# A change to a kernel

A Trainium2 kernel in raw Bass. Each change is traced through the code before it is run; then its result is given, and at the end why.

## The inputs

From the reference program:

~~~python
kernel_name = 'mk_decoder_postln_d1_seqx_r4_ef8fb2'
~~~

The reference program's inputs, by name, type and shape:

~~~text
x: float32 [16, 256, 256]
ctx_1024: float32 [16, 77, 256]
L0_attn_in_w: float32 [512, 256]
L0_attn_in_b: float32 [512]
L0_attn_conv_w: float32 [512, 1, 4]
L0_attn_conv_b: float32 [512]
L0_attn_xp_w: float32 [32, 512]
L0_attn_xp_b: float32 [32]
L0_attn_out_w: float32 [256, 16]
L0_attn_out_b: float32 [256]
L0_xattn_gamma_media: float32 [256]
L0_xattn_beta_media: float32 [256]
L0_xattn_gamma_lat: float32 [256]
L0_xattn_beta_lat: float32 [256]
L0_xattn_Wq: float32 [256, 1024]
L0_xattn_bq: float32 [1024]
L0_xattn_Wkv: float32 [256, 2048]
L0_xattn_bkv: float32 [2048]
L0_xattn_Wo: float32 [1024, 256]
L0_xattn_bo: float32 [256]
L0_ffn_expert_embeddings: float32 [8, 256]
L0_ffn_first_linear: float32 [8, 512, 256]
L0_ffn_second_linear: float32 [8, 256, 512]
~~~

## The kernel

This version passes the check below. Parts that the changes do not touch are left out, as marked.

~~~python
from contextlib import ExitStack
import concourse.bass as bass
from concourse import mybir
ACT = mybir.ActivationFunctionType
ALU = mybir.AluOpType
AX = mybir.AxisListType
F32 = mybir.dt.float32
F32R = mybir.dt.float32r
BF16 = mybir.dt.bfloat16
U32 = mybir.dt.uint32
H = 8
E = 8
NC = 77
NK = 333
NP = 334
# ... lines 16 to 33 stand in the diff
           "vector": dict(tensor=256, scalar=128, vector=127, gpsimd=155, sync=100),
           "gpsimd": dict(tensor=200, scalar=110, vector=58, gpsimd=88, sync=100),
           "sync": dict(tensor=100, scalar=100, vector=100, gpsimd=100, sync=100)}
    WAIT = dict(tensor=RANK["wt"], vector=RANK["wv"], scalar=RANK["ws"], gpsimd=RANK["wg"], sync=0.0)
    def __init__(self, nc, sem):
        self.nc = nc
        self.sem = sem
        self.ops = {}
        self.turns = {}
# ... lines 43 to 49 stand in the diff
    def order(self):
        for o in self.ops.values():
# ... lines 52 to 61 stand in the diff
        cand = {g: [] for g in engines}
        free = {g: 0.0 for g in engines}
        queue = {g: [] for g in engines}
        for n, o in self.ops.items():
            if not left[n]:
                ready[n] = 0.0
                cand[o["engine"]].append(n)
        todo = len(self.ops)
        while todo:
            best = None
            for g in engines:
                if cand[g]:
                    s = max(free[g], min(ready[n] for n in cand[g]))
                    if best is None or s < best[0]:
                        best = (s, g)
            assert best is not None, [n for n in left if left[n]][:20]
            s, g = best
            near = s + self.WAIT[g]
            n = min((n for n in cand[g] if ready[n] <= near), key=lambda n: (self.ops[n]["rank"], ready[n]))
            s = max(s, ready[n])
            cand[g].remove(n)
            o = self.ops[n]
            free[g] = s + o["cost"]
            end[n] = free[g]
            if o["slot"]:
                moved = max(moved, free[g] + 700.0) + o["move"]
                end[n] = moved + 1100.0
            queue[g].append(o)
            todo -= 1
            for m in after.get(n, ()):
# ... lines 92 to 98 stand in the diff
        return queue
    def emit(self):
        queue = self.order()
        wanted = {w for o in self.ops.values() for w in o["waits"]}
        count, mark = {}, {}
        for g, ops in queue.items():
            for o in ops:
                if o["slot"]:
                    count[o["slot"]] = count.get(o["slot"], 0) + 16
                    mark[o["name"]] = (o["slot"], count[o["slot"]])
                elif o["name"] in wanted:
                    count[g] = count.get(g, 0) + 1
                    mark[o["name"]] = (g, count[g])
        sems = {s: self.sem("s_" + s) for s in count}
        def run(g):
            def body(eng):
                seen = {}
                for o in queue.get(g, ()):
                    need = {}
                    for w in o["waits"]:
                        s, v = mark[w]
                        need[s] = max(v, need.get(s, 0))
                    for s, v in need.items():
                        if seen.get(s, 0) < v:
                            eng.wait_ge(sems[s], v)
                            seen[s] = v
                    last = o["issue"](eng)
                    if o["name"] in mark:
                        last.then_inc(sems[mark[o["name"]][0]], 16 if o["slot"] else 1)
            return body
        with self.nc.Block() as block:
            block.sync(run("sync"))
            block.tensor(run("tensor"))
            block.scalar(run("scalar"))
            block.vector(run("vector"))
            block.gpsimd(run("gpsimd"))
def decoder_layer(nc, x, xT, ctx_in, cols, consts, in_w, xp_w, out_w, Wq, Wkv, Wo, bo, w1, w2, out):
    NT = x.shape[0]
    RK = RANK
# ... lines 138 to 147 stand in the diff
        P = Program(nc, sem)
        op, dma = P.op, P.dma
        class Arena:
            def __init__(self, name, size, dt):
                self.t = es.enter_context(nc.sbuf_tensor(name, [128, size], dt))
                self.size, self.at = size, 0
            def take(self, *shape, at=None):
                n = 1
                for d in shape:
                    n *= d
                if at is None:
                    at = self.at
                    self.at += n
                    assert self.at <= self.size, (self.at, self.size)
                v = self.t[:, at:at + n]
                if len(shape) == 2:
                    v = v.rearrange("p (a b) -> p a b", a=shape[0])
                if len(shape) == 3:
                    v = v.rearrange("p (a b c) -> p a b c", a=shape[0], b=shape[1])
                return v
        R = Arena("R", 37200, F32R)
        F = Arena("F", 14700, F32)
        WQ = [R.take(2, 1024) for _ in range(2)]
        r_wkv = R.at
        WKV = [R.take(2, 2048) for _ in range(2)]
        r_wo = R.at
        WO = [R.take(8, 256) for _ in range(2)]
        r_s1 = R.at
        INW = [R.take(2, 512) for _ in range(2)]
        XPW = [R.take(4, 80) for _ in range(2)]
        OW = R.take(256)
# ... lines 179 to 196 stand in the diff
        HXB = F.take(1)
        MH = F.take(4)
        RUN = F.take(E)
        BO = F.take(256)
        f_s1 = F.at
        XTR = [F.take(2, 256) for _ in range(2)]
# ... lines 203 to 209 left out
        f_z1 = F.at
# ... lines 211 to 213 left out
        CZ = F.take(256)
        CTX = F.take(2, NC)
        f_x1b = F.at
        X1B = [F.take(2, 256) for _ in range(3)]
        f_pm = F.at
        PM = [F.take(2, NP) for _ in range(2)]
# ... lines 220 to 225 stand in the diff
        IF = F.take(2, 2)
        DW = F.take(2, 4)
        GT = F.take(2)
        OH = F.take(2, 2, 8)
        V8 = F.take(2, 8)
        G8 = F.take(2, 8)
        PR = F.take(2, 2, 8)
        SL = F.take(2, 2)
        NM = F.take(2, 2)
        RS = F.take(2, 2)
        stats = {}
        for k in ("a", "c", "d"):
# ... lines 238 to 255 stand in the diff
        PS = es.enter_context(nc.psum_tensor("PS", [128, 8 * 512], F32))
        bank = lambda k: PS[:, 512 * k:512 * (k + 1)]
        SA = [bank(0), bank(1)]
        PT = PS[:, 1024:1024 + 768]
        PO = PS[:, 1024 + 768:2048]
        PW = bank(4)
        D0, D1, D2 = bank(5), bank(6), bank(7)
        ident = KO[:, K_ID:K_ID + 128]
        pre = lambda i, name, *a: name.format(*a) if i >= 0 else None
        tc = lambda n: 65 + 1.04 * n
        ac = lambda n: 94 + 0.833 * n
        pc = lambda n: 150 + 2.1 * n
        def hi_lo(tag, raw, hi, lo, n, waits, rank, scale=1.0, free=(), lo_on="vector", rows=slice(0, 128)):
            op("scalar", tag + ".h", [*waits, *free], ac(n), rank,
               lambda e: e.activation(hi, raw, ACT.Copy, scale=scale))
            if lo_on == "gpsimd":
                op("gpsimd", tag + ".l", [tag + ".h", *waits, *free], pc(n), rank,
                   lambda e: e.tensor_tensor(lo, raw, hi.bitcast(F32), ALU.subtract))
                return
            op("vector", tag + ".l", [tag + ".h", *waits, *free], tc(n), rank,
               lambda e: e.scalar_tensor_tensor(lo, raw, scale, hi.bitcast(F32), ALU.mult, ALU.subtract))
        def split3(e, dst, w, xr, first, last):
            for n, (i, j) in enumerate(((0, 0), (0, 1), (1, 0))):
                r = e.matmul(dst, w[i], xr[j], start=first and n == 0, stop=last and n == 2,
                             skip_group_check=True)
            return r
        dma("sync", "ld.cols", [], "ld.cols", -98, lambda e: e.dma_start(CO, cols), kb=37)
        dma("sync", "ld.consts", [], "ld.consts", -96, lambda e: e.dma_start(KO, consts), kb=147)
        dma("sync", "ld.bo", [], "ld.bo", -50, lambda e: e.dma_start(BO, bo.partition_broadcast(128)), kb=128)
        raw_in = [
            ("wq0", Wq[:, :, 0:512], lambda W: W[:, :, 0:512], WQ, SCALE, 2, -5.9, 1, "vector"),
            ("wk0", Wkv[:, :, 0:512], lambda W: W[:, :, 0:512], WKV, 1.0, 2, -5.8, 2, "gpsimd"),
            ("wv0", Wkv[:, :, 1024:1536], lambda W: W[:, :, 1024:1536], WKV, 1.0, 2, -5.7, 0, "gpsimd"),
            ("wq1", Wq[:, :, 512:1024], lambda W: W[:, :, 512:1024], WQ, SCALE, 2, -5.2, 0, "vector"),
            ("wo0", Wo[:, 0:4, :], lambda W: W[:, 0:4, :], WO, 1.0, 4, -5.5, 1, "gpsimd"),
            ("wk1", Wkv[:, :, 512:1024], lambda W: W[:, :, 512:1024], WKV, 1.0, 2, -5, 1, "gpsimd"),
            ("wv1", Wkv[:, :, 1536:2048], lambda W: W[:, :, 1536:2048], WKV, 1.0, 2, -4.5, 0, "gpsimd"),
            ("wo1", Wo[:, 4:8, :], lambda W: W[:, 4:8, :], WO, 1.0, 4, -4.4, 1, "gpsimd"),
        ]
        for j in range(2):
            st = STG[0][:, 512 * j:512 * j + 512].rearrange("p (a b) -> p a b", a=2)
            c = slice(256 * j, 256 * j + 256)
            dma("sync", f"ld.inw{j}", [], f"ld.inw{j}", -100 + 1.5 * j,
                lambda e, st=st, c=c: e.dma_start(st, in_w[:, :, c]))
            hi_lo(f"inw{j}", st, INW[0][:, :, c], INW[1][:, :, c], 512, [f"ld.inw{j}"], -100 + 2.5 * j)
        stage_user = {0: "inw1"}
        for tag, src, view, W, scale, a, rank, n, lo_on in raw_in:
            st = STG[n].rearrange("p (a b) -> p a b", a=a)
# ... lines 304 to 307 left out
            dma("sync", "ld." + tag, before, f"ld.stg{n}", rank - 60,
                lambda e, st=st, src=src: e.dma_start(st, src), kb=512)
            hi_lo(tag, st, view(W[0]), view(W[1]), 1024, ["ld." + tag], rank, scale, lo_on=lo_on)
        STG_FREE = ["wv1.l", "wo1.l"]
        XPR = F.take(4, 32, at=f_y2)
        OWR = F.take(256, at=f_y2 + 128)
        dma("sync", "ld.xpw", [], "ld.xpw", -85, lambda e: e.dma_start(XPR, xp_w), kb=64)
        for k in range(3):
            n = 16 if k == 1 else 17
            dma("sync", f"ld.ow{k}", [], "ld.ow", -70,
                lambda e, k=k, n=n: e.dma_start(OWR[32 * k:32 * k + n, :], out_w[0:n, :]), kb=17)
        for k in range(2):
# ... lines 320 to 323 left out
            for s in range(2):
                op("gpsimd", f"kv.z{k}{s}", [], 100, -50,
                   lambda e, k=k, s=s: e.memset(KV[s][k][:, :, NK:NP].bitcast(F32), 0.0))
        for g in range(2):
            hi_lo(f"xpw{g}", XPR[:, :, 16 * g:16 * g + 16], XPW[0][:, :, 32 * g:32 * g + 16],
                  XPW[1][:, :, 32 * g:32 * g + 16], 64, ["ld.xpw", "xpw.z0", "xpw.z1"], -80, 0.5)
        op("gpsimd", "ow.z", [], 300, -70, lambda e: e.memset(OW[0:96, :].bitcast(F32), 0.0))
        op("gpsimd", "ys.z", [], 300, -70, lambda e: e.memset(YS[0:96, :].bitcast(F32), 1.0))
        for k, n in ((0, 17), (1, 16), (2, 17)):
            r = slice(32 * k, 32 * k + n)
            op("scalar", f"ow{k}", ["ld.ow2", "ow.z"], 370, -60,
               lambda e, r=r: e.activation(OW[r, :], OWR[r, :], ACT.Copy))
        op("vector", "ow.l", ["ow2"], 335, -60,
           lambda e: e.tensor_tensor(OW[64:81, :], OWR[64:81, :], OW[64:81, :].bitcast(F32), ALU.subtract))
        XPW_OK = ["xpw0.l", "xpw1.l", "xpw.s0", "xpw.s1"]
        OW_OK = ["ow0", "ow1", "ow.l", "ys.z"]
        op("gpsimd", "es.z", [], 100, -40, lambda e: e.memset(ES.bitcast(F32), 0.0))
        CE = CO[:, C_E:C_E + 16].rearrange("p (a b) -> p a b", a=2)
        hi_lo("es", CE, ES[:, :, 0:8], ES[:, :, 32:40], 16, ["ld.cols", "es.z"], -30)
        op("gpsimd", "hp.z", [], 100, -95, lambda e: e.memset(HP[:, :, 0:3], 0.0))
        op("gpsimd", "mh", [], 100, -90, lambda e: e.memset(MH, -0.5))
        op("gpsimd", "run.z", [], 100, -50, lambda e: e.memset(RUN, 0.0))
        op("gpsimd", "init.z", [], 900, -30, lambda e: e.memset(INIT_ALL, 0.0))
        op("vector", "bqs", ["ld.cols"], 80, -50,
           lambda e: e.tensor_scalar(BQS, CO[:, C_BQ:C_BQ + H], SCALE, None, ALU.mult))
        op("vector", "hxb", ["ld.cols"], 80, -80,
           lambda e: e.tensor_scalar(HXB, CO[:, C_XPB:C_XPB + 1], 0.5, None, ALU.mult))
        op("vector", "tri", ["ld.consts"], 100, -40,
# ... lines 352 to 363 stand in the diff
            st, mv, rs, nr = stats[kind]
            r = slice(0, rows)
            ag = list(again)
            for t in range(tiles):
                op("vector", f"{tag}.s{t}", [*waits, *ag], 345, rank,
                   lambda e, t=t: e.bn_stats(st[r, t, :], src(t)))
                op("vector", f"{tag}.m{t}", [f"{tag}.s{t}", *ag], 80, rank,
                   lambda e, t=t: e.bn_aggr(mv[r, t, :], st[r, t, :]))
            op("vector", f"{tag}.v", [f"{tag}.m{t}" for t in range(tiles)] + ag, 80, rank,
               lambda e: e.tensor_scalar(rs[r, 0:tiles], mv[r, 0:tiles, 1], EPS, None, ALU.add))
            op("gpsimd", f"{tag}.r", [f"{tag}.v", "mh"], 640, rank,
               lambda e: e.tensor_tensor(rs[r, 0:tiles], rs[r, 0:tiles], MH[r, 0:tiles], ALU.pow))
            if "scalar" in on[0:tiles]:
                op("vector", f"{tag}.n", [f"{tag}.r", *ag], 80, rank,
                   lambda e: e.scalar_tensor_tensor(nr[r, 0:tiles], mv[r, 0:tiles, 0], -1.0, rs[r, 0:tiles],
                                                    ALU.mult, ALU.mult))
            for t in range(tiles):
                if on[t] == "scalar":
                    op("scalar", f"{tag}.a{t}", [f"{tag}.n", *free], 409, rank,
                       lambda e, t=t: e.activation(dst(t), src(t), ACT.Identity, bias=nr[r, t:t + 1],
                                                   scale=rs[r, t:t + 1]))
                    continue
                op("vector", f"{tag}.a{t}", [f"{tag}.r", *free], 330, rank,
                   lambda e, t=t: e.tensor_scalar(dst(t), src(t), mv[r, t, 0:1], rs[r, t:t + 1],
                                                  ALU.subtract, ALU.mult))
            return [f"{tag}.a{t}" for t in range(tiles)]
        d2_order, d2_end = [], {}
        def d2(name, ends):
            d2_end[name] = ends
        for k in range(0, NB + 1):
            n, r = k + 1, k - 1
            if n < NB:
                d2_order += [f"cT{n}", f"in{n}.0", f"in{n}.1"]
            if r >= 0:
                d2_order += [f"rT{r}", f"lg{r}", f"lgT{r}"]
            if n < NB:
                d2_order += [f"xp{n}"]
            if r >= 0:
                d2_order += [f"cum{r}"]
            if n < NB:
                d2_order += [f"out{n}", f"zT{n}"]
# ... lines 405 to 408 left out
        def stage1(b):
# ... lines 410 to 422 left out
            hi_lo(f"xl{b}", XTR[s], XS[0], XS[1], 512, [f"ld.xt{b}"], rk(0), free=[pre(p, "in{}.1", p)],
                  lo_on=aside("xl"))
# ... lines 425 to 456 left out
            for k, (m0, m1) in enumerate(parts):
# ... lines 458 to 463 left out
                hi_lo(f"gs{b}.{k}", TH[:, ms, :], GS[0][:, ms, :], GS[1][:, ms, :], n, [f"g{b}.{k}"], rk(0.45),
                      free=[pre(p, "xp{}", p)], lo_on=aside("gs"))
            def xp(e):
# ... lines 467 to 501 left out
            st, mv, rs, nr = stats["a"]
# ... lines 503 to 555 left out
            n3 = norm(f"nc{b}", "c", lambda t: CR[0:NC, :], lambda t: CZ[0:NC, :], [f"ld.c{b}"], rk(0),
                      free=[pre(p, "cT{}", p)], again=[pre(p, "nc{}.a0", p)], rows=NC, tiles=1)
# ... lines 558 to 571 left out
        def head(b, h):
            i = 8 * b + h
            s, s2, half = b % 2, i % 2, h // 4
            kv = KV[s]
# ... lines 576 to 584 left out
            first = i % 2 == 0
# ... lines 586 to 680 left out
        def route(b):
            s, p = b % 2, b - 1
            X = X2E[s]
            rk = lambda f: 8 * b + RK["rt"] + RK["rtx"] * f
            free = [pre(b - 2, "st{}", b - 2)] + [pre(b - 2, "sc{}.{}", b - 2, k) for k in range(4)]
            if b < 2:
                free = [INIT_OK]
# ... lines 688 to 691 left out
            n4 = norm(f"n4{b}", "d", lambda t: Y2[:, t, :], lambda t: X[:, t, 0:256], [f"y2{b}"], rk(0),
                      free=free, again=[pre(p, "n4{}.a0", p), pre(p, "n4{}.a1", p)])
# ... lines 694 to 724 left out
            v = lambda name, waits, issue, f=0.4, cost=90: op("vector", f"{name}{b}", waits, cost, rk(f), issue)
            n = lambda name: f"{name}{b}"
            o = lambda name: pre(p, "{}{}", name, p)
            iota = KO[:, K_IOTA:K_IOTA + 8]
            D2l = D2[:, 0:80].rearrange("p (a b) -> p a b", a=2)
            v("l7", [n("lgT"), o("ix0."), o("ix1.")], lambda e: e.tensor_copy(LG, D2l[:, :, 0:8]))
            v("l8", [n("l7")], lambda e: e.tensor_tensor(LG, LG, D2l[:, :, 32:40], ALU.add))
            for t in range(2):
                v(f"mx{t}.", [n("l8"), o("d")], lambda e, t=t: e.max(M8[:, t, :], LG[:, t, :]))
                v(f"ix{t}.", [n(f"mx{t}."), o("if")], lambda e, t=t: e.max_index(I8[:, t, :], M8[:, t, :], LG[:, t, :]))
            v("if", [n("ix0."), n("ix1."), o("oh1.1.")], lambda e: e.tensor_copy(IF, I8[:, :, 0:2]))
            v("d", [n("mx0."), n("mx1."), o("e")],
              lambda e: e.tensor_tensor(DW[:, :, 0], M8[:, :, 1], M8[:, :, 0], ALU.subtract))
            op("scalar", n("e"), [n("d"), o("w2"), o("dn")], 95, rk(0.4),
               lambda e: e.activation(DW[:, :, 1], DW[:, :, 0], ACT.Exp))
            v("dn", [n("e"), o("w1")], lambda e: e.tensor_scalar(DW[:, :, 0], DW[:, :, 1], 1.0, None, ALU.add))
            v("w1", [n("dn"), o("w81.")], lambda e: e.reciprocal(DW[:, :, 2], DW[:, :, 0]))
            v("w2", [n("w1"), o("w81.")], lambda e: e.tensor_tensor(DW[:, :, 3], DW[:, :, 1], DW[:, :, 2], ALU.mult))
            v("gt", [n("e"), o("oh0.1."), o("oh1.1.")],
              lambda e: e.tensor_scalar(GT, DW[:, :, 1], 0.0, None, ALU.is_gt))
            for t in range(2):
                v(f"oh{t}.0.", [n("if"), o("pr0.")],
                  lambda e, t=t: e.tensor_scalar(OH[:, 0, t, :], iota, IF[:, t, 0:1], None, ALU.is_equal))
                v(f"oh{t}.1.", [n("if"), n("gt"), o("pr1.")],
                  lambda e, t=t: e.tensor_scalar(OH[:, 1, t, :], iota, IF[:, t, 1:2], GT[:, t:t + 1],
                                                 ALU.is_equal, ALU.mult))
            ohs = [n(f"oh{t}.{j}.") for t in range(2) for j in range(2)]
            v("ob", [*ohs, o("cum")], lambda e: e.tensor_tensor(OHB[:, :, :], OH[:, 0], OH[:, 1], ALU.add))
            for t in range(2):
                w8 = X[:, t, 257:265]
                v(f"wa{t}.", [n(f"oh{t}.0."), n("w1"), *free],
                  lambda e, t=t, w8=w8: e.tensor_scalar(w8, OH[:, 0, t, :], DW[:, t, 2:3], None, ALU.mult))
                v(f"w8{t}.", [n(f"wa{t}."), n(f"oh{t}.1."), n("w2")],
                  lambda e, t=t, w8=w8: e.scalar_tensor_tensor(w8, OH[:, 1, t, :], DW[:, t, 3:4], w8,
                                                               ALU.mult, ALU.add))
            def cum(e):
                m = lambda dst, w, t, a, z: e.matmul(D2[:, 8 * dst:8 * dst + 8], w[:, :], OHB[:, t, :], start=a,
                                                     stop=z, skip_group_check=True)
                m(0, TRI, 0, True, True)
                m(1, ONE, 0, False, False)
                m(1, TRI, 1, False, True)
# ... lines 766 to 772 stand in the diff
            v("run", [n("pos")], lambda e: e.tensor_tensor(RUN, RUN, D2[:, 16:24], ALU.add), 0.5)
# ... lines 774 to 780 stand in the diff
            v("sl", [n("pr0."), n("pr1."), o("sx")],
              lambda e: e.tensor_reduce(SL.rearrange("p a b -> p (a b)"), PR.rearrange("p a b c -> p (a b) c"),
                                        AX.X, ALU.add), 0.5)
            old = [pre(b - 2, "sc{}.{}", b - 2, k) for k in range(4)]
            v("sx", [n("sl"), *old], lambda e: e.tensor_scalar(
                IX[:, s, :], SL.rearrange("p a b -> p (a b)"), FAR, FAR, ALU.mult, ALU.add), 0.5)
            for k in range(4):
# ... lines 788 to 877 stand in the diff
                    op("vector", f"f.s{k}", [f"ld.a{n}"], 345, rk + n,
                       lambda e, n=n, t=t, k=k: e.bn_stats(st[:, k, :], AC[n][:, t, :]))
                    op("vector", f"f.m{k}", [f"f.s{k}"], 80, rk + n,
                       lambda e, k=k: e.bn_aggr(mv[:, k, :], st[:, k, :]))
                c = slice(2 * n, 2 * n + 2)
                op("vector", f"f.v{n}", [f"f.m{2 * n + t}" for t in range(2)], 80, rk + n,
                   lambda e, c=c: e.tensor_scalar(rs[:, c], mv[:, c, 1], EPS, None, ALU.add))
                op("gpsimd", f"f.r{n}", [f"f.v{n}", "mh"], 640, rk + n,
                   lambda e, c=c: e.tensor_tensor(rs[:, c], rs[:, c], MH[:, 0:2], ALU.pow))
                op("vector", f"f.n{n}", [f"f.r{n}"], 80, rk + n,
                   lambda e, c=c: e.scalar_tensor_tensor(nr[:, c], mv[:, c, 0], -1.0, rs[:, c], ALU.mult, ALU.mult))
                for t in range(2):
                    k = 2 * n + t
                    g = on[k % 4]
                    a = AC[n][:, t, :]
                    if g == "scalar":
                        f = lambda e, a=a, k=k: e.activation(a, a, ACT.Identity, bias=nr[:, k:k + 1],
                                                             scale=rs[:, k:k + 1])
                    else:
                        f = lambda e, a=a, k=k: e.tensor_scalar(a, a, rs[:, k:k + 1], nr[:, k:k + 1],
                                                                ALU.mult, ALU.add)
                    op(g, f"f.o{k}", [f"f.n{n}"], 490, rk + n, f)
                dma("sync", f"st.o{n}", [f"f.o{2 * n + t}" for t in range(2)], "st.o", rk + n,
                    lambda e, n=n, rows=rows: e.dma_start(out[rows, :].rearrange("(t p) n -> p t n", p=128), AC[n]))
            op("sync", "end", [f"st.o{n}" for n in range(NCH)], 10, rk + 50, lambda e: None)
        def keep_warm(name, waits, dst, n, rank):
            def body(e):
                for _ in range(n):
                    r = e.matmul(dst[:, 0:128], ONE[:, :], ONE[:, :], start=True, stop=True)
                return r
# ... lines 908 to 922 stand in the diff
            for w in o["waits"]:
                flat += d2_end[w[1]] if isinstance(w, tuple) else [w]
            o["waits"] = flat
        P.sizes = (R.at, F.at)
        P.emit()
        return P
def layout(inputs):
    import numpy as np
    f = lambda n: np.asarray(inputs[n], dtype=np.float32)
    L = {}
    xx = f("x")
    nt = xx.shape[0] * xx.shape[1]
    cap = nt // E
    L["x"] = xx.reshape(nt, 256)
    L["xT"] = xx.reshape(nt, 256).T
    L["ctx_in"] = f("ctx_1024")
    cols = np.zeros((128, C_END), np.float32)
# ... lines 940 to 951 left out
    cols[:, C_E:C_E + 16] = f("L0_ffn_expert_embeddings").T.reshape(2, 128, 8).transpose(1, 0, 2).reshape(128, 16)
    L["cols"] = cols
    k = np.zeros((128, K_END), np.float32)
    k[:, K_ID:K_ID + 128] = np.eye(128)
    k[:, K_TRI:K_TRI + 128] = np.triu(np.ones((128, 128)))
    k[:, K_IOTA:K_IOTA + 16] = np.tile(np.arange(8), 2)
# ... lines 958 to 963 stand in the diff
    L["xp_w"] = c(f("L0_attn_xp_w").T)
    L["out_w"] = np.concatenate([f("L0_attn_out_w").T, f("L0_attn_out_b")[None]], 0)
    L["Wq"] = c(f("L0_xattn_Wq"))
    L["Wkv"] = c(f("L0_xattn_Wkv"))
    L["Wo"] = c(f("L0_xattn_Wo"))
    L["bo"] = f("L0_xattn_bo")
    L["w1"] = f("L0_ffn_first_linear").transpose(0, 2, 1).reshape(E, 2, 128, 512).transpose(0, 2, 1, 3)
    L["w2"] = f("L0_ffn_second_linear").transpose(0, 2, 1).reshape(E, 4, 128, 256).transpose(0, 2, 1, 3)
    return {n: np.ascontiguousarray(a) for n, a in L.items()}
_INS = ["x", "xT", "ctx_in", "cols", "consts", "in_w", "xp_w", "out_w", "Wq", "Wkv", "Wo", "bo", "w1", "w2"]
def kernel(**inputs):
# ... lines 975 to 979 left out
    L = layout(inputs)
    arrays, args = {}, []
    for name in _INS:
        a = L[name]
        arrays[f"in_{name}_dram"] = a
        args.append(nc.dram_tensor(f"in_{name}_dram", a.shape, _mybir.dt.from_np(a.dtype), kind="ExternalInput").ap())
    nt = L["x"].shape[0]
    args.append(nc.dram_tensor("out_0_dram", [nt, 256], F32, kind="ExternalOutput").ap())
    decoder_layer(nc, *args)
    r = _run(nc, [arrays], core_ids=[0])
    return _np.asarray(r.results[0]["out_0_dram"]).reshape(nt // 256, 256, 256)
~~~

## The check

Each version is built for the chip and then run in the instruction-level simulator with its race detector on. The run must end, and the outputs must be finite and agree with the reference within bounds. A version can fail by a data race, a semaphore race, a deadlock, NaN or inf, wrong values, a read of memory that it has not written, or a refusal by the build. The simulator fills memory that was never written with NaN and refuses most reads of bytes that still belong to an earlier tile.

## Change 1, to the kernel above

~~~diff
--- before.py
+++ after.py
@@ -16,18 +16,17 @@
 ROW = 272
 EPS = 1e-5
 FAR = 65536.0
+EARLY = 3
 C_INB, C_CB, C_CW, C_XPB, C_BQ, C_BKV, C_GM, C_BM, C_GL, C_BL, C_E = 0, 4, 8, 24, 25, 33, 49, 51, 53, 55, 57
 C_END = 73
-K_ID, K_TRI, K_IOTA, K_BASE, K_TOK, K_DUMP = 0, 128, 256, 272, 288, 290
-K_END = 294
+K_ID, K_TRI, K_IOTA, K_BASE, K_TOK, K_DUMP, K_LATE = 0, 128, 256, 272, 288, 290, 294
+K_END = 302
 RANK = dict(Q=-1.3, K=-1.3, q=-1.2, k=-1.2, V=-1.0, Vc=-1.0, v=-1.0, vc=-1.0, S=-0.6, m=-0.5, x=-0.5, r=-0.4,
             T0=0.0, T1=0.0, pt0=0.0, pt1=0.0, PV=0.3, o=0.3, W=0.6, s1=-4.0, s1x=8.0, rt=8.0, rtx=2.0,
             wt=0.0, wv=0.0, ws=0.0, wg=0.0, gs=1, kvl=1, xl=1, pc=1, fT=-0.55)
 WARM0 = ["one"] * 4 + ["inw0.h", "inw0.l", "hp0.1", "z0.0.0", "z0.0.1", "z0.1.2", "z0.2.1", "z0.2.2", "z0.2.3",
          "th0.0", "g0.0", "th0.1", "g0.1", "gs0.0.l", "ea0", "tb0", "a0", "zb0", "bb0", "scan0", "yh0.0", "ys0.l",
          "y10", "n10.s0", "n10.s1", "n10.v", "n10.r", "n10.n", "n10.z0", "lt0.0", "lt0.1", "kv0.h"]
-WARM1 = ["y2{}", "n4{}.s0", "n4{}.v", "n4{}.r", "n4{}.a1", "x2t{}.h", "lgc{}", "l8{}", "e{}", "oh1.1.{}", "pos{}",
-         "v8{}", "sx{}", "sx{}", "sx{}", "sx{}", "sx{}", "sx{}", "sx{}", "sx{}", "sx{}", "sx{}", "sx{}", "sx{}", "sx{}", "sx{}", "sx{}", "sx{}", "sx{}", "ld.g0", "ie0", "fx0.0.h", "fx0.0.l"]
 class Program:
     LAG = {"tensor": dict(tensor=200, scalar=197, vector=196, gpsimd=200, sync=100),
            "scalar": dict(tensor=300, scalar=150, vector=152, gpsimd=175, sync=100),
@@ -43,7 +42,9 @@
     def op(self, engine, name, waits, cost, rank, issue):
         assert name not in self.ops, name
         self.ops[name] = dict(engine=engine, name=name, waits=list(waits), cost=cost, rank=rank,
-                              issue=issue, slot=None, late=0.0, move=0.0)
+                              issue=issue, behind=[], slot=None, late=0.0, move=0.0)
+    def after(self, name, *others):
+        self.ops[name]["behind"] = list(others)
     def dma(self, engine, name, waits, slot, rank, issue, cost=470.0, kb=256):
         self.op(engine, name, waits, cost, rank, issue)
         self.ops[name].update(slot=slot, late=1900.0, move=kb * 1024 / 350.0)
@@ -52,10 +53,10 @@
             o["waits"] = [w for w in o["waits"] if w is not None]
             for w in o["waits"]:
                 assert w in self.ops, (o["name"], w)
-        left = {n: len(set(o["waits"])) for n, o in self.ops.items()}
+        left = {n: len({*o["waits"], *o["behind"]}) for n, o in self.ops.items()}
         after = {}
         for n, o in self.ops.items():
-            for w in set(o["waits"]):
+            for w in {*o["waits"], *o["behind"]}:
                 after.setdefault(w, []).append(n)
         ready, end, moved = {}, {}, 0.0
         engines = sorted({o["engine"] for o in self.ops.values()})
@@ -92,7 +93,7 @@
                 left[m] -= 1
                 if not left[m]:
                     ready[m] = max(end[w] + self.LAG[self.ops[w]["engine"]][self.ops[m]["engine"]]
-                                   for w in self.ops[m]["waits"])
+                                   for w in [*self.ops[m]["waits"], *self.ops[m]["behind"]])
                     cand[self.ops[m]["engine"]].append(m)
         self.planned = max(end.values())
         self.endt = end
@@ -138,10 +139,12 @@
     NB = NT // 256
     CAP = NT // E
     CT = CAP // 128
+    PT2 = max(CT, 2)
+    PN = 128 * PT2
     NI = NB * H
     SCALE = 128.0 ** -0.5
-    xs = nc.dram_tensor("xs", [NT, ROW], F32, kind="Internal").ap()
-    acc = nc.dram_tensor("acc", [NT + CAP, 256], F32, kind="Internal").ap()
+    xs = nc.dram_tensor("xs", [NT + 256 * EARLY, ROW], F32, kind="Internal").ap()
+    acc = nc.dram_tensor("acc", [NT + PN, 256], F32, kind="Internal").ap()
     es = ExitStack()
     with es:
         sem = lambda name: es.enter_context(nc.semaphore(name))
@@ -179,18 +182,22 @@
         XS = [R.take(2, 256) for _ in range(2)]
         GS = [R.take(4, 256) for _ in range(2)]
         YS = R.take(256)
+        r_x = R.at
         XT2 = [R.take(2, 256) for _ in range(2)]
         ES = R.take(2, 40)
+        r_ring = R.at
         KV = [[R.take(2, NP) for _ in range(2)] for _ in range(2)]
         QS = [[R.take(256) for _ in range(2)] for _ in range(3)]
         KS = [[R.take(NP) for _ in range(2)] for _ in range(3)]
         VS = [[R.take(3, 256) for _ in range(2)] for _ in range(2)]
         PTS = [[R.take(768) for _ in range(2)] for _ in range(2)]
         OS = [[R.take(256) for _ in range(2)] for _ in range(2)]
-        FW1 = [[R.take(2, 512, at=b + 1024 * k) for k in range(2)] for b in (r_s1, r_wkv)]
-        FW2 = [[R.take(4, 256, at=b + 2048 + 1024 * k) for k in range(2)] for b in (r_s1, r_wkv)]
-        FX = [[R.take(2, CAP, at=r_wkv + 4096 + 2048 * s + 2 * CAP * k) for k in range(2)] for s in range(2)]
-        FI = [[R.take(4, CAP, at=b + 4 * CAP * k) for k in range(2)] for b in (0, r_wo)]
+        r_fw = (r_s1, r_wkv, r_ring, r_ring + 4096, r_ring + 8192)
+        FW1 = [[R.take(2, 512, at=b + 1024 * k) for k in range(2)] for b in r_fw]
+        FW2 = [[R.take(4, 256, at=b + 2048 + 1024 * k) for k in range(2)] for b in r_fw]
+        FX = [[R.take(2, PN, at=r_wkv + 4096 + 2048 * s + 2 * PN * k) for k in range(2)] for s in range(2)]
+        FI = [[R.take(4, PN, at=b + 4 * PN * k) for k in range(2)] for b in (0, r_wo)]
+        assert r_ring + 12288 <= R.at and r_fw[0] + 4096 <= r_x
         CO = F.take(C_END)
         KO = F.take(K_END)
         BQS = F.take(H)
@@ -220,6 +227,7 @@
         X2E = [F.take(2, ROW) for _ in range(2)]
         f_y2 = F.at
         Y2 = F.take(2, 256)
+        f_lgt = F.at
         LGT = F.take(256)
         LG = F.take(2, 8)
         M8 = F.take(2, 8)
@@ -238,18 +246,19 @@
             stats[k] = (F.take(2, 6), F.take(2, 2), F.take(4), F.take(4))
         tail_stats = (F.take(32, 6), F.take(32, 2), F.take(32), F.take(32))
         STG = [F.take(1024, at=k) for k in (f_pm, f_x1b, f_z1)]
-        INIT = F.take(CT, ROW, at=f_y2 - 4 * ROW)
+        INIT = F.take(PT2, ROW, at=f_y2 - 4 * ROW)
         INIT_ALL = F.take(4 * ROW, at=f_y2 - 4 * ROW)
-        XSL = [F.take(CT, ROW, at=f_s1 + 5400 + CT * ROW * s) for s in range(2)]
-        YO = [F.take(CT, 256, at=f_s1 + 5400 + 2 * 1088 + CT * 256 * s) for s in range(2)]
         RW1 = [F.take(2, 512, at=f_s1 + 2048 * s) for s in range(2)]
         RW2 = [F.take(4, 256, at=f_s1 + 2048 * s + 1024) for s in range(2)]
+        XSL = [F.take(PT2, ROW, at=f_s1 + 4096 + PT2 * ROW * s) for s in range(2)]
+        YO = [F.take(PT2, 256, at=f_s1 + 4096 + 2 * 1088 + PT2 * 256 * s) for s in range(2)]
         NCH = NT // 256
-        AC = [F.take(2, 256, at=f_s1 + 512 * s) for s in range(NCH)]
-        assert f_s1 + 5400 + 2 * 1088 + 2 * 1024 <= f_y2 and f_s1 + 512 * NCH <= f_y2
+        AC = [F.take(2, 256, at=(f_x1b if n < 8 else f_s1) + 512 * (n % 8)) for n in range(NCH)]
+        assert f_s1 + 4096 + 2 * 1088 + 2 * 1024 <= f_x1b and f_x1b + 512 * 8 <= f_lgt
         I8 = es.enter_context(nc.sbuf_tensor("I8", [128, 2, 8], U32))
         IX = es.enter_context(nc.sbuf_tensor("IX", [128, 2, 4], U32))
         IE = es.enter_context(nc.sbuf_tensor("IE", [128, 2, 4], U32))
+        WE = es.enter_context(nc.sbuf_tensor("WE", [128, 2, 4], F32))
         TRI = es.enter_context(nc.sbuf_tensor("TRI", [128, 128], BF16))
         ONE = es.enter_context(nc.sbuf_tensor("ONE", [128, 128], BF16))
         OHB = es.enter_context(nc.sbuf_tensor("OHB", [128, 2, 8], BF16))
@@ -352,12 +361,14 @@
            lambda e: e.tensor_copy(TRI[:, :], KO[:, K_TRI:K_TRI + 128]))
         op("vector", "one", [], 100, -40, lambda e: e.memset(ONE[:, :], 1.0))
         op("vector", "init.id", ["init.z", "ld.consts"], 80, -30,
-           lambda e: e.tensor_copy(INIT[:, :, 256:257], KO[:, K_DUMP:K_DUMP + CT].unsqueeze(2)))
-        for n in range(E):
+           lambda e: e.tensor_copy(INIT[:, :, 256:257], KO[:, K_DUMP:K_DUMP + PT2].unsqueeze(2)))
+        for n in range(0, xs.shape[0], PN):
+            m = min(PN, xs.shape[0] - n)
             dma("sync", f"init.{n}", ["init.id"], "init", -20,
-                lambda e, n=n: e.dma_start(xs[n * CAP:(n + 1) * CAP, :].rearrange("(t p) n -> p t n", p=128), INIT), kb=136 * CT)
+                lambda e, n=n, m=m: e.dma_start(xs[n:n + m, :].rearrange("(t p) n -> p t n", p=128),
+                                                INIT[:, 0:m // 128, :]), kb=136 * m // 128)
         dma("sync", "init.acc", ["init.id"], "init", -20,
-            lambda e: e.dma_start(acc[NT:NT + CAP, :].rearrange("(t p) n -> p t n", p=128), INIT[:, :, 0:256]), kb=128 * CT)
+            lambda e: e.dma_start(acc[NT:NT + PN, :].rearrange("(t p) n -> p t n", p=128), INIT[:, :, 0:256]), kb=128 * PT2)
         INIT_OK = "init.acc"
         def norm(tag, kind, src, dst, waits, rank, free=(), again=(), rows=128, tiles=2,
                  on=("vector", "scalar")):
@@ -766,7 +777,7 @@
                 m(2, ONE, 0, False, False)
                 return m(2, ONE, 1, False, True)
             op("tensor", n("cum"), [n("ob"), "tri", "one", d2_turn(f"cum{b}")], 130, rk(0.5), cum)
-            d2(f"cum{b}", [n("pos"), n("run")])
+            d2(f"cum{b}", [n("pos"), n("run")] + ([n("g8x")] if b == NB - 1 else []))
             v("pos", [n("cum"), o("run"), "run.z", o("pr1."), o("pr0.")], lambda e: e.tensor_tensor(
                 V8, D2[:, 0:16].rearrange("p (a b) -> p a b", a=2),
                 RUN.unsqueeze(1).to_broadcast([128, 2, 8]), ALU.add), 0.5)
@@ -774,7 +785,11 @@
             v("g8", [n("pos"), o("v8")], lambda e: e.scalar_tensor_tensor(
                 G8, V8, 1.0 / FAR, KO[:, K_BASE:K_BASE + 16].rearrange("p (a b) -> p a b", a=2),
                 ALU.mult, ALU.add), 0.5)
-            v("v8", [n("g8")], lambda e: e.scalar_tensor_tensor(V8, V8, float(CAP), G8, ALU.is_gt, ALU.add), 0.5)
+            if b == NB - 1:
+                v("g8x", [n("g8"), n("cum")], lambda e: e.scalar_tensor_tensor(
+                    G8[:, :, 0:EARLY], D2[:, 0:16].rearrange("p (a b) -> p a b", a=2)[:, :, 0:EARLY], 1.0 / FAR,
+                    KO[:, K_LATE:K_LATE + 2 * EARLY].rearrange("p (a b) -> p a b", a=2), ALU.mult, ALU.add), 0.5)
+            v("v8", [n("g8"), n("g8x") if b == NB - 1 else None], lambda e: e.scalar_tensor_tensor(V8, V8, float(CAP), G8, ALU.is_gt, ALU.add), 0.5)
             for j in range(2):
                 v(f"pr{j}.", [n("v8"), *ohs, o("sl")],
                   lambda e, j=j: e.tensor_tensor(PR[:, j], OH[:, j], V8, ALU.mult), 0.5)
@@ -788,90 +803,111 @@
                 dma("gpsimd", f"sc{b}.{k}", [n("sx"), *n4, n("id"), n("w80."), n("w81."), INIT_OK], f"sc{s}",
                     rk(0.6), lambda e, k=k: e.indirect_dma_start(
                         out=xs, out_offset=bass.IndirectOffsetOnAxis(ap=IX[:, s, k:k + 1], axis=0),
-                        in_=X[:, k % 2, :], in_offset=None, bounds_check=NT - 1, oob_is_err=False), cost=1050,
+                        in_=X[:, k % 2, :], in_offset=None, bounds_check=xs.shape[0] - 1, oob_is_err=False), cost=1050,
                     kb=136)
         lastq = NI - 1
-        S1_DONE = [f"out{NB - 1}", f"y1{NB - 1}", f"gs{NB - 1}.0.l", f"ys{NB - 1}.l", f"xp{NB - 1}"]
+        l = NB - 1
+        S1_DONE = [f"xl{l}.l", f"in{l}.1", f"z{l}.3.3", f"gs{l}.0.l", f"xp{l}", f"scan{l}", f"ys{l}.l", f"out{l}",
+                   f"y1{l}", f"n1{l}.x0", f"n1{l}.x1", f"n1{l}.z0", f"n1{l}.z1", f"zT{l}", f"kv{l}.l", f"nc{l}.a0",
+                   f"cT{l}", f"kc{l}.l"]
         QKV_DONE = [f"Q{lastq}", f"K{lastq}", f"V{lastq // 2}", f"Vc{lastq // 2}"]
-        ROUTED = [f"sc{b}.{k}" for b in (NB - 2, NB - 1) for k in range(4)]
-        W1B = [5, 6, 7, 4]
-        def expert(g):
-            s = g % 2
-            X, Y, IH, W1, W2 = XSL[s], YO[s], FI[s], FW1[s], FW2[s]
-            rk = lambda f: 8 * NB + 10 + 8 * g + 8 * f
-            start = S1_DONE if s == 0 else [*QKV_DONE, *S1_DONE]
-            p = g - 1
-            for k, (raw, src, W, after) in enumerate(((RW1[s], w1[g], W1, "U"), (RW2[s], w2[g], W2, "Y"))):
-                dma("sync", f"ld.f{g}.{k}", [*S1_DONE, pre(g - 2, "fw{}.{}.l", g - 2, k)], f"ld.f{s}{k}", rk(-2),
-                    lambda e, raw=raw, src=src: e.dma_start(raw, src), kb=512)
-                last = f"U{g - 2}.3" if k == 0 else f"Y{g - 2}.{CT - 1}"
-                hi_lo(f"fw{g}.{k}", raw, W[0], W[1], 1024, [f"ld.f{g}.{k}"], rk(-1.2),
-                      free=start if g < 2 else [last], lo_on="gpsimd")
-            dma("sync", f"ld.g{g}", [*ROUTED, *S1_DONE, pre(g - 2, "yo{}.{}", g - 2, CT - 1), pre(g - 2, "fT{}", g - 2),
-                                     f"n4{NB - 1}.a0", pre(g - 2, "ie{}", g - 2)],
+        HEADS_DONE = [*QKV_DONE, f"PV{lastq}", f"PV{lastq - 1}", f"W{lastq}", f"W{lastq - 1}"]
+        scattered = lambda *bs: [f"sc{b}.{k}" for b in bs for k in range(4)]
+        passes = ([(e, CT, e * CAP) for e in range(E)] + [(e, 2, NT + 256 * e) for e in range(EARLY)])
+        NPASS = len(passes)
+        adds = lambda k: [f"sa{k}.{t}" for t in range(passes[k][1])] if k >= 0 else []
+        u_free = {5: [f"q{lastq}.l", f"vl{lastq // 2}"], 6: [f"k{lastq}.l", f"vcl{lastq // 2}"], 4: [f"y2{l}"],
+                  7: [f"run{l}", f"pos{l}", f"g8x{l}"]}
+        y_free = {2: [f"o{lastq}.l"], 3: [f"o{lastq}.l"]}
+        u_turn = [b for k in range(NPASS) for b in ((5, 6, 4, 5, 6, 4, 5, 6)[4 * k:4 * k + 4] if k < 2 else (5, 6, 4, 5) if k < EARLY else (6, 4, 7, 5))]
+        fw_free, fi_free = {}, {}
+        def expert(k):
+            g, nt, row0 = passes[k]
+            s, N, first = k % 2, 128 * nt, k < E
+            fw = g if g < EARLY else 3 + g % 2
+            X, Y, IH, W1, W2 = XSL[s], YO[s], FI[s], FW1[fw], FW2[fw]
+            rk = lambda f: 8 * NB + 10 + 8 * min(k, E) + 3 * max(k - E, 0) + 8 * f
+            p, pp = k - 1, k - 2
+            if first:
+                start = S1_DONE if fw == 0 else QKV_DONE if fw == 1 else HEADS_DONE
+                for j, (raw, src, W) in enumerate(((RW1[s], w1[g], W1), (RW2[s], w2[g], W2))):
+                    dma("sync", f"ld.f{k}.{j}", [*S1_DONE, pre(pp, "fw{}.{}.l", pp, j)], f"ld.f{s}{j}", rk(-2),
+                        lambda e, raw=raw, src=src: e.dma_start(raw, src), kb=512)
+                    hi_lo(f"fw{k}.{j}", raw, W[0], W[1], 1024, [f"ld.f{k}.{j}"], rk(-1.2),
+                          free=fw_free.get((fw, j), start), lo_on="gpsimd")
+                fw_free[fw, 0], fw_free[fw, 1] = [f"U{k}.3"], [f"Y{k}.{nt - 1}"]
+            f = k if first else g
+            lists = scattered(NB - 3, NB - 2) if k < EARLY else scattered(NB - 2, NB - 1)
+            dma("sync", f"ld.g{k}", [*lists, *S1_DONE,
+                                     pre(pp, "fT{}", pp), pre(pp, "ie{}", pp), pre(pp, "we{}", pp)],
                 f"ld.g{s}", rk(-1.5), lambda e: e.dma_start(
-                    X, xs[g * CAP:(g + 1) * CAP, :].rearrange("(t p) n -> p t n", p=128)), kb=136 * CT)
-            op("vector", f"ie{g}", [f"ld.g{g}"] + [pre(g - 2, "sa{}.{}", g - 2, t) for t in range(CT)], 90, rk(0),
-               lambda e: e.tensor_copy(IE[:, s, 0:CT], X[:, :, 256]))
+                    X[:, 0:nt, :], xs[row0:row0 + N, :].rearrange("(t p) n -> p t n", p=128)), kb=136 * nt)
+            op("vector", f"ie{k}", [f"ld.g{k}", *adds(pp)], 90, rk(0),
+               lambda e: e.tensor_copy(IE[:, s, 0:nt], X[:, 0:nt, 256]))
+            op("vector", f"we{k}", [f"ld.g{k}"] + ([f"yo{pp}.{t}" for t in range(passes[pp][1])] if k > 1 else []),
+               90, rk(0), lambda e: e.tensor_copy(WE[:, s, 0:nt], X[:, 0:nt, 257 + g]))
             def ft(e):
                 for c in range(2):
-                    for t in range(CT):
+                    for t in range(nt):
                         r = e.transpose(SA[c][:, 128 * t:128 * t + 128], X[:, t, 128 * c:128 * c + 128], ident)
                 return r
-            op("tensor", f"fT{g}", [f"ld.g{g}", pre(p, "fx{}.1.l", p), f"x{lastq}.0", f"x{lastq}.1"], 880, rk(RK["fT"]) if g else rk(0), ft)
+            op("tensor", f"fT{k}", [f"ld.g{k}", pre(p, "fx{}.1.l", p), f"x{lastq}.0", f"x{lastq}.1"], 220 * nt,
+               rk(RK["fT"]) if k else rk(0), ft)
             for c in range(2):
-                free = QKV_DONE if g < 2 else [f"U{g - 2}.3"]
-                op("scalar", f"fx{g}.{c}.h", [f"fT{g}", *free], ac(CAP), rk(0.1),
-                   lambda e, c=c: e.activation(FX[s][0][:, c, :], SA[c][:, 0:CAP], ACT.Copy))
-                op("vector", f"fx{g}.{c}.l", [f"fx{g}.{c}.h"], tc(CAP), rk(0.1),
-                   lambda e, c=c: e.tensor_tensor(FX[s][1][:, c, :], SA[c][:, 0:CAP],
-                                                  FX[s][0][:, c, :].bitcast(F32), ALU.subtract))
+                free = [*QKV_DONE] if k < 2 else [f"U{pp}.3"]
+                op("scalar", f"fx{k}.{c}.h", [f"fT{k}", *free], ac(N), rk(0.1),
+                   lambda e, c=c: e.activation(FX[s][0][:, c, 0:N], SA[c][:, 0:N], ACT.Copy))
+                op("vector", f"fx{k}.{c}.l", [f"fx{k}.{c}.h"], tc(N), rk(0.1),
+                   lambda e, c=c: e.tensor_tensor(FX[s][1][:, c, 0:N], SA[c][:, 0:N],
+                                                  FX[s][0][:, c, 0:N].bitcast(F32), ALU.subtract))
             for m in range(4):
-                pb = bank(W1B[m])[:, 0:CAP]
+                ub = u_turn[4 * k + m]
+                pb = bank(ub)[:, 0:N]
                 def up(e, m=m, pb=pb):
                     for c in range(2):
-                        r = split3(e, pb, [W1[k][:, c, 128 * m:128 * m + 128] for k in range(2)],
-                                   [FX[s][k][:, c, :] for k in range(2)], c == 0, c == 1)
+                        r = split3(e, pb, [W1[j][:, c, 128 * m:128 * m + 128] for j in range(2)],
+                                   [FX[s][j][:, c, 0:N] for j in range(2)], c == 0, c == 1)
                     return r
-                free = [pre(p, "i{}.{}.l", p, m)] if g else [f"y2{NB - 1}", f"run{NB - 1}", f"pos{NB - 1}",
-                                                            f"k{lastq}.l", f"q{lastq}.l"]
-                op("tensor", f"U{g}.{m}", [f"fx{g}.0.l", f"fx{g}.1.l", f"fw{g}.0.l", *free], 1320,
+                op("tensor", f"U{k}.{m}", [f"fx{k}.0.l", f"fx{k}.1.l", f"fw{f}.0.l", *u_free[ub]], 330 * nt,
                    rk(0.2 + 0.1 * m), up)
-                free = [pre(g - 2, "Y{}.{}", g - 2, CT - 1)] if g > 1 else [*QKV_DONE, f"W{lastq}"]
-                op("scalar", f"i{g}.{m}.h", [f"U{g}.{m}", *free], ac(CAP), rk(0.2 + 0.1 * m),
-                   lambda e, m=m, pb=pb: e.activation(IH[0][:, m, :], pb, ACT.Relu))
-                op("vector", f"i{g}.{m}.l", [f"i{g}.{m}.h"], tc(CAP), rk(0.2 + 0.1 * m),
-                   lambda e, m=m, pb=pb: e.scalar_tensor_tensor(IH[1][:, m, :], pb, 0.0,
-                                                                IH[0][:, m, :].bitcast(F32), ALU.max, ALU.subtract))
-            for t in range(CT):
-                pb = bank(2 + t % 2)[:, 0:256]
+                u_free[ub] = [f"i{k}.{m}.l"]
+                free = [f"Y{pp}.{passes[pp][1] - 1}"] if k > 1 else HEADS_DONE if s else QKV_DONE
+                op("scalar", f"i{k}.{m}.h", [f"U{k}.{m}", *free], ac(N), rk(0.2 + 0.1 * m),
+                   lambda e, m=m, pb=pb: e.activation(IH[0][:, m, 0:N], pb, ACT.Relu))
+                op("vector", f"i{k}.{m}.l", [f"i{k}.{m}.h"], tc(N), rk(0.2 + 0.1 * m),
+                   lambda e, m=m, pb=pb: e.scalar_tensor_tensor(IH[1][:, m, 0:N], pb, 0.0,
+                                                                IH[0][:, m, 0:N].bitcast(F32), ALU.max, ALU.subtract))
+            for t in range(nt):
+                yb = 2 + t % 2
+                pb = bank(yb)[:, 0:256]
                 def down(e, t=t, pb=pb):
                     for m in range(4):
-                        r = split3(e, pb, [IH[k][:, m, 128 * t:128 * t + 128] for k in range(2)],
-                                   [W2[k][:, m, :] for k in range(2)], m == 0, m == 3)
+                        r = split3(e, pb, [IH[j][:, m, 128 * t:128 * t + 128] for j in range(2)],
+                                   [W2[j][:, m, :] for j in range(2)], m == 0, m == 3)
                     return r
-                k = g * CT + t - 2
-                free = f"yo{k // CT}.{k % CT}" if k >= 0 else f"o{lastq}.l"
-                op("tensor", f"Y{g}.{t}", [f"i{g}.{m}.l" for m in range(4)] + [f"fw{g}.1.l", free], 1320,
+                op("tensor", f"Y{k}.{t}", [f"i{k}.{m}.l" for m in range(4)] + [f"fw{f}.1.l", *y_free[yb]], 1320,
                    rk(0.6 + 0.1 * t), down)
-                op("scalar", f"yo{g}.{t}", [f"Y{g}.{t}"] + [pre(g - 2, "sa{}.{}", g - 2, k) for k in range(CT)]
-                   + [f"n4{NB - 1}.a0"],
+                y_free[yb] = [f"yo{k}.{t}"]
+                op("scalar", f"yo{k}.{t}", [f"Y{k}.{t}", f"we{k}", *adds(pp), *S1_DONE],
                    480, rk(0.6 + 0.1 * t), lambda e, t=t, pb=pb: e.activation(
-                       Y[:, t, :], pb, ACT.Copy, scale=X[:, t, 257 + g:258 + g]))
-                dma("gpsimd", f"sa{g}.{t}", [f"yo{g}.{t}", f"ie{g}"] + [pre(p, "sa{}.{}", p, k) for k in range(CT)]
-                    + [f"st{NB - 1}", f"st{NB - 2}", INIT_OK],
+                       Y[:, t, :], pb, ACT.Copy, scale=WE[:, s, t:t + 1]))
+                dma("gpsimd", f"sa{k}.{t}", [f"yo{k}.{t}", f"ie{k}", *adds(p), f"st{NB - 1}", f"st{NB - 2}", INIT_OK],
                     f"sa{s}", rk(0.8 + 0.1 * t), lambda e, t=t: e.indirect_dma_start(
                         out=acc, out_offset=bass.IndirectOffsetOnAxis(ap=IE[:, s, t:t + 1], axis=0),
-                        in_=Y[:, t, :], in_offset=None, bounds_check=NT + CAP - 1, oob_is_err=True,
+                        in_=Y[:, t, :], in_offset=None, bounds_check=NT + PN - 1, oob_is_err=True,
                         compute_op=ALU.add), cost=1050, kb=128)
         def finish():
-            added = [f"sa{g}.{t}" for g in (E - 2, E - 1) for t in range(CT)]
+            most = [*adds(E - 2), *adds(E - 1)]
+            room = [*HEADS_DONE, *scattered(NB - 2, NB - 1), f"st{NB - 1}", f"st{NB - 2}", f"x{lastq}.0", f"x{lastq}.1",
+                    f"p{lastq}.0", f"p{lastq}.1", f"y2{NB - 1}", f"n4{NB - 1}.a0", f"n4{NB - 1}.a1"]
             st, mv, rs, nr = tail_stats
-            rk = 8 * NB + 8 * E + 40
+            rk = 8 * NB + 8 * NPASS + 40
             on = ("vector", "scalar", "gpsimd", "scalar")
             for n in range(NCH):
                 rows = slice(256 * n, 256 * n + 256)
-                dma("sync", f"ld.a{n}", added, f"ld.a{n}", rk + n,
+                added = most if n < NB - 1 else [*adds(NPASS - 2), *adds(NPASS - 1)]
+                free = room if n < 8 else [f"fw{E - 2 + j}.{i}.l" for i in range(2) for j in range(2)]
+                dma("sync", f"ld.a{n}", [*added, *free], f"ld.a{n}", rk + n,
                     lambda e, n=n, rows=rows: e.dma_start(AC[n], acc[rows, :].rearrange("(t p) n -> p t n", p=128)))
                 for t in range(2):
                     k = 2 * n + t
@@ -908,15 +944,13 @@
             op("tensor", name, ["one", *waits], 56 * n, rank, body)
         for n, w in enumerate(WARM0):
             keep_warm(f"warm{n}", [w, pre(n - 1, "warm{}", n - 1)], PW, 8, 1e5 + n)
-        for n, w in enumerate(WARM1):
-            keep_warm(f"warm.r{n}", [f"o{NI - 1}.l", w.format(NB - 1)], bank(2), 8, 1e5 + n)
         for b in range(NB):
             stage1(b)
             for h in range(H):
                 head(b, h)
             route(b)
-        for g in range(E):
-            expert(g)
+        for k in range(NPASS):
+            expert(k)
         finish()
         for o in P.ops.values():
             flat = []
@@ -958,6 +992,7 @@
     k[:, K_BASE:K_BASE + 16] = np.tile((cap * np.arange(8) - 1 - FAR) / FAR, 2)
     k[:, K_TOK:K_TOK + 2] = np.arange(128)[:, None] + 128 * np.arange(2)
     k[:, K_DUMP:K_DUMP + 4] = nt + np.arange(128)[:, None] + 128 * np.arange(4)
+    k[:, K_LATE:K_LATE + 2 * EARLY] = np.tile((nt + 256 * np.arange(EARLY) - 1 - FAR) / FAR, 2)
     L["consts"] = k
     c = lambda w: w.reshape(-1, 128, w.shape[-1]).transpose(1, 0, 2)
     L["in_w"] = c(f("L0_attn_in_w").T)
~~~

### Trace

**Step 1. The hunks.**
- Constants: `EARLY = 3`, `K_LATE` at column 294, `K_END` 302; `WARM1` goes.
- `Program`: a `behind` list, counted in `order`, never in `emit`.
- Shapes: `PT2`, `PN`; `xs` grows to `NT + 768` rows, `acc` to `NT + PN`.
- Arena R: five `FW1`/`FW2` sites (`r_s1`, `r_wkv`, three in `r_ring`).
- Arena F: `XSL` and `YO` move down, to `f_s1 + 4096` and up, `AC` to `f_x1b` and `f_s1`; outside the arena, `WE` is new.
- Init: loops over the longer `xs` in chunks of `PN`.
- Route: `g8x` for the last block; the scatter bound rises.
- Experts: passes of (expert, tiles, first row), 8 plus 3; banks from `u_turn`.
- Finish: of the adds, chunks before the last wait only for those of experts E-2 and E-1.
- Warm-up loop over bank 2 removed; `K_LATE` filled in `layout`.

**Step 2. `behind`.** Does a queue-only edge lose a real wait? `after` is never called, so every `behind` is `[]`. The method does not collide with the local dict `after`. Nothing changes.

**Step 3. Sizes.** The strides (1088 per `XSL`, 1024 per `YO`, four dump columns) allow CT up to 4; take NT = 4096, NB = 16, CAP = 512, PN = 512. `xs` has 4864 rows: nine init chunks of 512, then one with m = 256 and `INIT[:, 0:2, :]`. Late expert 0 gets dump tiles 0,1, expert 1 tiles 2,3, expert 2 tiles 0,1. Dump rows stay distinct within each scatter-add and reach at most NT + 511, inside `acc`. All share slot "init" at rank -20, and `init.acc` was created last and is queued last, so its count covers them.

**Step 4. Late indices.** `g8x` computes pos/65536 + (nt + 256e - 1 - 65536)/65536, pos being the count within the block. `sx` multiplies by FAR and adds FAR, giving nt + 256e + pos - 1; all are exact multiples of 2^-16. pos is at most 256, so two tiles suffice. Does the capacity test survive? `v8` still compares `V8`, which includes `RUN`, with CAP, and adds 1, moving the row past 65536, beyond the bound. Unselected entries give FAR, also dropped. Shapes are [128,2,3] for all three operands and only `D2` is in PSUM, so the VectorE limit of one PSUM tensor holds. `d2(f"cum{b}", ...)` and bank 7's list include `g8x`; `v8` waits for it.

**Step 5. Early reads of `xs`.** `ld.g0` to `ld.g2` wait for `scattered(NB-3, NB-2)`, not for the last block. Does `sc15` write rows they read? For experts 0 to 2 it goes to rows 4096 and up, and for others to rows 1536 and up; the early reads cover 0 to 1535. The bytes are disjoint. A detector counting an indirect DMA as the whole tensor would object, but the four `sc{b}.k` were already mutually unordered writers of `xs`.

The semaphore `sc1` serves blocks 13 and 15. Can block 15's increments satisfy the wait for block 13? `sx15` waits for `old`, all of `sc13`, so no. Passes 3 to 10 wait for blocks 14 and 15.

**Step 6. Arena R.** `r_s1` plus 4096 covers INW 2048, XPW 640, OW 256, XS 1024 and 128 of GS. Their readers `in`, `xp`, `out` are in `S1_DONE`. `XT2` and `ES`, still needed by the last route, begin at `r_x`, 6272 in. The ring sites cover KV (2672), QS (to 4208), KS (to 6212), VS (to 9284) and PTS to 12288. `HEADS_DONE` has the last two `PV` and the last Q, K, V; the score matmul lies behind `PV` in the chain. Sites 3 and 4 alternate with `fw_free`, while sites 0 to 2 keep their weights for passes 8 to 10, which wait on `fw{g}`.

**Step 7. Arena F.** `XSL`/`YO` end at f_s1 + 8320, asserted below `f_x1b`, so the last head's PM and X1B are untouched. The stage buffers under them are guarded by the longer `S1_DONE`; some producers are in left-out lines. `AC[0..7]` spans X1B 1536, PM 1336, X2E 1088 and 136 of Y2; `room` names scatters, `st`, `y2`, `n4`, `p`, `PV`. Later chunks lie on RW1/RW2, freed by `fw6`/`fw7` `.l`. The total of F cannot be formed; its printed growth is eight elements.

**Step 8. `WE` and DMA slots.** `we{k}` writes after `yo{k-2}`; `yo{k}` waits for `we{k}`. `XSL[s]` is reloaded after `fT`, `ie`, `we` of k-2, the only remaining readers. Every `sa{k}` waits for `adds(k-1)`, so accumulates on repeated dump rows are ordered between passes. Late passes add only tokens of block 15, so `ld.a0` to `ld.a14` read rows that they do not touch.

**Step 9. PSUM turns.** Pass 0 uses 5,6,4,5, pass 1 uses 6,4,5,6, pass 2 uses 5,6,4,5, later 6,4,7,5. After a bank's first use, each use waits for the `.l` of the previous user. Question: is `U{k}.3` always last of its pass? `FX[s]` is freed by `U{pp}.3` alone. `U0.2` waits for `y2{l}`, `U0.3` only for `i0.0.l`, so the planner may queue `U0.3` first. Then `fx2` would be ordered after `U0.2` only through `fT2`. `fT2` waits for `fx1.1.l`, two full transposition and split rounds after `x{lastq}`, roughly 6 µs by the printed costs, with the last head's work ranked ahead. `y2{l}` follows the same `x` by a comparable or shorter chain, and `U0.2` ranks 13.2 against 21.6 for `fT2`. So `U0.2` should be queued before `fT2`, and PE order then covers `FX`. The head's costs are left out, so this does not close entirely. For k = 3, bank 7 depends on `run`, finished long before `ld.g3` lands.

**Step 10. Deadlock.** Queues come from one simulated topological order; every wait is a dependency in it. No cycle appears, and removing `WARM1` leaves no waiter. Names such as `p{lastq}.0`, `vcl`, `kc{l}.l` are in unseen lines, and `order` would assert if one were missing.

**Step 11. Weighing.** No certain fault was found. The riskiest access is `fx2` overwriting `FX[0]` while `U0.2` might still read it, closed by the wait on `fT{k}` if `U0.2` is queued before it. Next is the early read of `xs` beside the last scatter, closed by `K_LATE` placing those rows elsewhere. A pass is forecast, with a data race as the main alternative.

Verdict before the run: it passes the check (chance of passing: 64 in 100).

### Result

The version failed with a data race.

~~~text
RaceCondition: Single-core race (core 0)
READ(R) without proper synchronization with prior op WRITE(R) which is Activation instruction #1371, but this READ is only synchronized with Activation instructions through #1370.
Prior Instruction I-12443 : ACT Activation wait:S[s_tensor]>=1351 out=[dt.float32r@R_set+8192:[[37200, 128], [1, 512]]] in=[dt.float32@PS_set:[[4096, 128], [1, 512]], 0, 1, 0] func=ActivationFunctionType.Copy  update:S[s_scalar]++1
Current Instruction I-8956 :  PE Matmult wait:S[s_vector]>=2310 out=[dt.float32@PS_set+2048:[[4096, 128], [1, 512]]] in=[dt.float32r@R_set+8192:[[37200, 128], [1, 512]], dt.float32r@R_set+16640:[[37200, 128], [1, 128]]] start_tensor_calc=True stop_tensor_calc=False tile_size=(128, 128) tile_position=(0, 0) 
~~~

## Trying a fix

Step 9 found this: Activation #1371 is `fx2.0.h`, bank 0 into `FX[0]` at R+8192. The matmult is `U0.2`: bank 4, weights at R+16640, m=2. `U{pp}.3` did not cover it. Every `U{pp}.m` must be awaited; `fw_free[fw, 0]` makes the same slip.

~~~diff
--- before.py
+++ after.py
@@ -836,5 +836,5 @@
                     hi_lo(f"fw{k}.{j}", raw, W[0], W[1], 1024, [f"ld.f{k}.{j}"], rk(-1.2),
                           free=fw_free.get((fw, j), start), lo_on="gpsimd")
-                fw_free[fw, 0], fw_free[fw, 1] = [f"U{k}.3"], [f"Y{k}.{nt - 1}"]
+                fw_free[fw, 0], fw_free[fw, 1] = [f"U{k}.{m}" for m in range(4)], [f"Y{k}.{nt - 1}"]
             f = k if first else g
             lists = scattered(NB - 3, NB - 2) if k < EARLY else scattered(NB - 2, NB - 1)
@@ -855,5 +855,5 @@
                rk(RK["fT"]) if k else rk(0), ft)
             for c in range(2):
-                free = [*QKV_DONE] if k < 2 else [f"U{pp}.3"]
+                free = [*QKV_DONE] if k < 2 else [f"U{pp}.{m}" for m in range(4)]
                 op("scalar", f"fx{k}.{c}.h", [f"fT{k}", *free], ac(N), rk(0.1),
                    lambda e, c=c: e.activation(FX[s][0][:, c, 0:N], SA[c][:, 0:N], ACT.Copy))
~~~

All four readers of `FX[s]` and of `FW1` now precede the next write, whatever order the bank waits give them. `y2{l}` depends on no expert, so no cycle arises, and no space is added. `Y` tiles keep their order, because their bank waits are for the same `o{lastq}.l` or follow the ordered `yo`. A hidden fault may remain: the early `ld.g` loads beside the last scatter, the early `ld.a` loads beside the late adds, or a buffer guard in left-out lines. Chance of passing: 69 in 100.

The patched version passed the check.

The run confirms that the patched version passes the check; it was not run on a chip. It cures the fault: `fx2` may no longer overlap a late `U0.2`, and the rest of the change stays. The `fw_free` hunk was not tested alone.

The releases that still name only `Y{k}.{nt - 1}` rest on queue order. The tiles of a pass share every wait but the bank's. That wait names a `yo`, or for `Y0.0` and `Y0.1` the same `o{lastq}.l`, that the planner has ready no later for the lower tile, and the lower tile also has the lower rank.

## Why change 1 failed

In a kernel that orders its engines by waits alone, as this one does, a buffer may be overwritten only after waits cover each engine instruction that reads it; one sibling stands for the others only where it is ordered after them. Before the change, all four first-pass `U0.m` shared one `free` list, so they became ready together and rank put m = 3 last. Later passes waited on `i{p}.{m}.l`, bank by bank.

A chip could compute wrong values too: the Trainium skill's big-picture page says engines synchronize only through semaphores, and no wait held `fx2.0.h` back until `U0.2` had read. The message reports the race and shows no wrong value.

The trace in hindsight. Step 9 asked the right question, "is `U{k}.3` always last of its pass?", and found that `U0.3` may be queued first. It then set the danger aside by estimate: `y2{l}` was taken to follow by "a comparable or shorter chain", and rank 13.2 was set against 21.6. Both ranks are computed correctly, counted from 8·NB. But `n = min((n for n in cand[g] if ready[n] <= near), ...)` compares ranks only among ready operations, and `U0.2` is not a candidate before `y2{l}`. Step 11's "closed by" therefore rested on a condition that no printed line enforces, and the message shows that it failed. The read of `U0.2` came after the write of `fx2.0.h`, which waits for `fT2`, so `U0.2` was queued behind `fT2` and step 9's conclusion was false. The patched version no longer needs that queue order, because `fx2` waits for `U0.2` itself.

To carry over. When a change gives sibling operations different waits under a planner that reorders ready work, recheck every release that names only the last sibling; it must wait for all of them or rest on an order that the waits and the queue are shown to fix. Rank settles that order only where the earlier sibling is ready by the time the planner would pick the later one, and a rough estimate of the chains does not settle it.
